# A change to a kernel

A Trainium2 kernel in raw Bass for eight cores. Each change is traced through the code before it is run; then its result is given, and at the end why.

## The inputs

From the reference program:

~~~python
kernel_name = 'mk_xattn_seq_d2_seqx_r2_32ed6f'
~~~

The reference program's inputs, by name, type and shape, before any split over the cores:

~~~text
x: float32 [16, 256, 512]
ctx_1024: float32 [16, 256, 512]
mask_Bx1x1xS2_if1: int32 [16, 1, 1, 256]
mask_Bx1xSxS2_if1: int32 [16, 1, 256, 256]
L0_xattn_wq: float32 [512, 1024]
L0_xattn_wk: float32 [512, 1024]
L0_xattn_wv: float32 [512, 1024]
L0_xattn_wo: float32 [1024, 512]
L0_xattn_norm_w: float32 [512]
L1_xattn_sa_wq: float32 [512, 512]
L1_xattn_sa_bq: float32 [512]
L1_xattn_sa_wk: float32 [512, 512]
L1_xattn_sa_bk: float32 [512]
L1_xattn_sa_wv: float32 [512, 512]
L1_xattn_sa_bv: float32 [512]
L1_xattn_sa_wo: float32 [512, 512]
L1_xattn_sa_bo: float32 [512]
L1_xattn_ca_wq: float32 [512, 512]
L1_xattn_ca_bq: float32 [512]
L1_xattn_ca_wk: float32 [512, 512]
L1_xattn_ca_bk: float32 [512]
L1_xattn_ca_wv: float32 [512, 512]
L1_xattn_ca_bv: float32 [512]
L1_xattn_ca_wo: float32 [512, 512]
L1_xattn_ca_bo: float32 [512]
L1_xattn_ffn_w1: float32 [2048, 512]
L1_xattn_ffn_b1: float32 [2048]
L1_xattn_ffn_w2: float32 [512, 2048]
L1_xattn_ffn_b2: float32 [512]
L1_xattn_ln1_g: float32 [512]
L1_xattn_ln1_b: float32 [512]
L1_xattn_ln2_g: float32 [512]
L1_xattn_ln2_b: float32 [512]
L1_xattn_ln3_g: float32 [512]
L1_xattn_ln3_b: float32 [512]
~~~

## The kernel

This version passes the check below. Parts that the changes do not touch are left out, as marked.

~~~python
from contextlib import ExitStack
import concourse.bass as bass
from concourse import mybir
ALU = mybir.AluOpType
ACT = mybir.ActivationFunctionType
AX = mybir.AxisListType
F32 = mybir.dt.float32
F32R = mybir.dt.float32r
I32 = mybir.dt.int32
P = 128
D = 512
S = 256
H = 16
B = 2
CORES = 8
KC = D // P
TB = S // P
UF = 256
CU = UF // P
PIECE = KC * UF
LO = PIECE
F = 2048
NG = F // UF
RMS_EPS = 1e-6
LN_EPS = 1e-5
MASKED = -1e30
RSQRT_SEED = float(0x5F3759DF)
RSQRT_STEPS = 3
RSQRT_OPS = 2 + 4 * RSQRT_STEPS
L0, SA, CA, FFN = range(4)
HEAD = {L0: 64, SA: 32, CA: 32}
HU = {n: UF // d for n, d in HEAD.items()}
ITEMS = ([(L0, 0, 0), (L0, 0, 1), (L0, 1, 0), (L0, 1, 1), (L0, 2, 0), (L0, 3, 0), (L0, 2, 1), (L0, 3, 1)]
         + [(layer, u, b) for layer in (SA, CA) for b in range(B) for u in range(H * 32 // UF)])
NI = len(ITEMS)
G0 = [sum(HU[ITEMS[m][0]] for m in range(i)) for i in range(NI + 1)]
NH = G0[NI]
UNIT = [{L0: 0, SA: 4, CA: 6}[layer] + u for layer, u, _ in ITEMS]
KINDS = ("q", "k", "v", "wo")
def last_item(layer, b):
    return max(i for i in range(NI) if ITEMS[i][0] == layer and ITEMS[i][2] == b)
def first_of_unit(i):
    return i == UNIT.index(UNIT[i])
def item_of(g):
    return max(i for i in range(NI) if G0[i] <= g)
W_NAMES = [(kind, n) for n in range(8) for kind in KINDS] + [(f, g) for g in range(NG) for f in ("w1", "w2")]
NEARLY = 6
EARLY = 2
NSPLIT = 4
FILL = 6
FIRST_LOADS = "p0 p1 p2 p3 cols p4 x0 p5 p6 p7 x1"
PLAN = """
# ... lines 53 to 166 left out
LAYER_NAME = {"sa": SA, "ca": CA, "ffn": FFN}
HEAD_STAGES = {"s": "scores", "e": "exp", "t": "tr", "a": "att", "f": "fill"}
def entry(token):
    name, _, part = token.lstrip("+*").partition(".")
    half = name[-1] if name[-1] in "ab" else ""
    name = name[:len(name) - len(half)]
    kind = name.rstrip("0123456789")
    n = name[len(kind):]
    if token[0] in "+*":
        return ("piece", (kind + n, int(part)) if part else (kind, int(n)))
    if half:
        return ("job", (kind, int(n)), "ab".index(half))
    if kind in HEAD_STAGES:
        return (HEAD_STAGES[kind], int(n))
    if kind == "wo":
        return ("job", ("wo", int(n), int(part)), None)
    if kind == "nv":
        return ("job", ("nv", int(n)), None)
    if kind in LAYER_NAME:
        return ("job", ("xT", LAYER_NAME[kind], int(n), int(part)), None)
    if kind == "ln":
        return ("ln", part, int(n))
    if kind == "res":
        return ("res", LAYER_NAME[part[:-1]], int(part[-1]))
    if kind == "m":
        return ("merge", int(n), int(part))
    if kind == "zero":
        return ("zero", int(n), int(part))
    if kind == "mask":
        return ("mask", LAYER_NAME[part[:-1]], int(part[-1]))
    return (kind, int(n))
SCHEDULE = [entry(token) for token in PLAN.split()]
JOBS = []
# ... lines 200 to 202 left out
JOB = {name: n for n, name in enumerate(JOBS)}
JOB_HI = {}
for _n, _name in enumerate(JOBS):
    JOB_HI[_name] = sum(x[0] not in ("wo", "nv") for x in JOBS[:_n + 1])
PIECES = [e[1] for e in SCHEDULE if e[0] == "piece"]
NPC = len(PIECES)
NSTAGE = 3
WARM_UP = 40
DVE_LO = {entry(token)[1] for token in PLAN.split() if token[0] == "*"}
LN_LAST = 5
LAST_OPS = 4
SPLIT = set(PIECES[:NSPLIT])
def hi_count(p, half):
    return sum(2 if x in SPLIT else 1 for x in PIECES[:p]) + (half + 1 if PIECES[p] in SPLIT else 1)
def lo_count(name, half=1):
    mine = [x for x in PIECES if (x in DVE_LO) == (name in DVE_LO)]
    return sum(2 if x in SPLIT else 1 for x in mine[:mine.index(name)]) + (half + 1 if name in SPLIT else 1)
def pack_row_groups(layer):
    return P // HEAD[layer]
def pack_count(i, r):
    per = {L0: 0, SA: 3, CA: 3}
    return sum(per[ITEMS[m][0]] for m in range(i + 1) if r < pack_row_groups(ITEMS[m][0]))
PARTS = ((0, 0), (0, 1), (1, 0))
def matmul3(pe, out, lhs, rhs, first, last):
    for n, (a, b) in enumerate(PARTS):
        mm = pe.matmul(out, lhs[a], rhs[b], start=first and n == 0, stop=last and n == 2)
    return mm
def rsqrt_ops(eng, v, r, t, chain):
    chain(eng.tensor_scalar(r.bitcast(I32), v.bitcast(I32), -0.5, RSQRT_SEED, ALU.mult, ALU.add))
    chain(eng.tensor_scalar(v, v, -0.5, None, ALU.mult))
    for _ in range(RSQRT_STEPS):
        chain(eng.tensor_tensor(t, r, r, ALU.mult))
        chain(eng.tensor_tensor(t, t, v, ALU.mult))
        chain(eng.tensor_scalar(t, t, 1.5, None, ALU.add))
        chain(eng.tensor_tensor(r, r, t, ALU.mult))
def chain_on(eng, s, base):
    done = [0]
    def chain(ins):
        done[0] += 1
        ins.then_inc(s, 1)
        eng.wait_ge(s, base + done[0])
    return chain
def wait_from(eng, s, n):
    if n > 0:
        eng.wait_ge(s, n)
COL_NW = 0
COL_BIAS = {(layer, kind): KC + (3 * n + m) * KC for n, layer in enumerate((SA, CA)) for m, kind in enumerate("qkv")}
COL_B1 = KC + 6 * KC
NCOL = COL_B1 + F // P
def decoder(nc, x, acts, w, cols, rows, mask_k, mask_qk, out):
    with ExitStack() as ctx:
        def sb(name, shape, dt=F32):
            return ctx.enter_context(nc.sbuf_tensor(name, shape, dt))
        def ps(name):
            return ctx.enter_context(nc.psum_tensor(name, [P, 512], F32))
        def sem(name):
            return ctx.enter_context(nc.semaphore(name))
        ring = sb("ring", [P, 2, 4, 2 * PIECE], F32R)
        S_W = 2 * PIECE
        V_AT = 4 * S_W
        V_W = {layer: HU[layer] * P for layer in HEAD}
        region = sb("region", [P, V_AT + TB * V_W[SA]], F32R)
# ... lines 265 to 267 left out
        pT = [sb(f"pT_{n}", [P, 2, TB, S], F32R) for n in ("hi", "lo")]
        oT = [sb(f"oT_{n}", [P, CU, S], F32R) for n in ("hi", "lo")]
        probs = sb("probs", [P, 3, TB, S])
        X = [sb(f"x{b}", [P, TB, D]) for b in range(B)]
# ... lines 272 to 284 left out
        rstd = sb("rstd", [P, B, TB])
        rtmp = sb("rtmp", [P, B, TB])
        stats = sb("stats", [P, TB, 6])
        mv = sb("mv", [P, TB, 2])
        ve = sb("ve", [P, TB])
        root = sb("root", [P, TB + 1])
        shift = sb("shift", [P, 1])
        rs = sb("rs", [P, TB])
        ntmp = sb("ntmp", [P, TB])
        early = pack[:, 0, 0:2 * PIECE].rearrange("p (n m c t) -> p n m c t", n=2, m=EARLY, c=CU)
        def hidden_parts(m):
            return [early[:, part, m] if m < EARLY else pT[part][:, m % 2] for part in range(2)]
        def hidden_raw(m):
            return mask_raw[:, :, :].bitcast(F32) if m < EARLY else probs[:, m % 2, :, :]
        scores_ps = [ps("scores0"), ps("scores1")]
        probsT_ps = [ps("probsT0"), ps("probsT1")]
        out_ps = [ps("out0"), ps("out1")]
        job_ps = [ps("job0"), ps("job1")]
        y_ps = [scores_ps, probsT_ps]
# ... lines 304 to 315 left out
        s_job = sem("s_job")
# ... lines 317 to 329 left out
        s_merged = sem("s_merged")
# ... lines 331 to 337 left out
        s_y = sem("s_y")
        s_yadd = sem("s_yadd")
        s_bn = sem("s_bn")
        s_stats = sem("s_stats")
        s_ln = sem("s_ln")
        s_rs = sem("s_rs")
        s_center = sem("s_center")
        s_normed = sem("s_normed")
        s_last = sem("s_last")
        s_sqrt = sem("s_sqrt")
        s_last_gain = sem("s_last_gain")
        s_last_shift = sem("s_last_shift")
        s_fin = sem("s_fin")
        stages = [(stage[:, n, :], s_w[n]) for n in range(NSTAGE)] + [
            (rows_sb[:, :, :, :].rearrange("p n r f -> p (n r f)")[:, n * PIECE:(n + 1) * PIECE], s_early[n])
            for n in range(NEARLY - NSTAGE)]
        def stage_of(p):
            if p < NEARLY:
                return *stages[p], 16
            return *stages[p % NSTAGE], 16 * ((p - NEARLY) // NSTAGE + 2)
        def S_view(n):
            return [region[:, n * S_W + part * LO:n * S_W + part * LO + PIECE].rearrange("p (c t) -> p c t", c=KC)
                    for part in range(2)]
        def source(kind, i):
            layer, _, b = ITEMS[i]
            if layer == L0:
                return 2 * b + (kind != "q")
            return 1 if layer == CA and kind != "q" else 0
        def v_windows(i):
            layer = ITEMS[i][0]
            size = TB * V_W[layer]
            if layer == L0:
                at = V_AT + i % 2 * size
            else:
                at = V_AT if i % 2 else 2 * S_W
            return region[:, at:at + size].rearrange("p (t w) -> p t w", t=TB)
        def v_columns(part, i, side=None):
            flat = v_windows(i).rearrange("p t (c w) -> p (t c) w", c=CU)
            if HEAD[ITEMS[i][0]] == 64:
                cols = flat.rearrange("p g (x e) -> p g x e", e=64)
                return cols[:, :, 0:4:3] if part == 0 else cols[:, :, 1:3]
            cols = flat.rearrange("p g (x e) -> p g x e", e=32)
            if part == 0:
                return cols[:, :, 0:16:5]
            return cols[:, :, 2:8:5] if side == 0 else cols[:, :, 8:14:5]
        def ring_slot(kind, n):
            return ring[:, n % 2, KINDS.index(kind), :]
# ... lines 385 to 389 left out
        FFN_ORDER = [(f, g) for g in range(NG) for f in ("w1", "w2")]
        def piece_dest(name):
            kind, n = name
            if kind in ("xT", "cT", "cT2"):
                at = 2 * n if kind == "xT" else 2 * n + 1 if kind == "cT" else 1
                flat = region[:, at * S_W:(at + 1) * S_W]
            elif kind in KINDS:
                flat = ring_slot(kind, n)
            else:
                flat = ffn_places[FFN_ORDER.index(name)]
            return [flat[:, part * LO:part * LO + PIECE] for part in range(2)]
        def wide(flat, name):
            return flat.rearrange("p (c f) -> p c f", c=CU if name[0] in ("wo", "w2") else KC)
        def weights(name):
            return [wide(x, name) for x in piece_dest(name)]
        def qk_view(i):
            if ITEMS[i][0] == L0:
                return pack[:, i % 2, 0:4 * CU * S].rearrange("p (n c t) -> p n c t", n=4, c=CU)
            return nat
        def pack_view(i):
            return pack[:, i % 2, :].rearrange("p (n h t) -> p n h t", n=2, h=8)
        def wait_packed(eng, i):
            for r in range(pack_row_groups(ITEMS[i][0])):
                eng.wait_ge(s_pack[r], 16 * pack_count(i, r))
# ... lines 414 to 445 left out
        def wait_weights(eng, name, half=1):
            eng.wait_ge(s_wlo_dve if name in DVE_LO else s_wlo_pool, lo_count(name, half))
        def ln_batch(k):
            return k % 2
        block = ctx.enter_context(nc.Block())
        @block.sync
        def _(sp):
            def load_piece(p):
                if p >= NEARLY:
                    before = p - NSTAGE if p >= NEARLY + NSTAGE else p - NEARLY
                    wait_weights(sp, PIECES[before])
                kind, n = PIECES[p]
                if kind in ("xT", "cT", "cT2"):
                    src = acts[n, 0 if kind == "xT" else 1]
                else:
                    src = w[W_NAMES.index((kind, n))]
                place, loaded, _ = stage_of(p)
                sp.dma_start(place, src).then_inc(loaded, 16)
            def load_mask(layer, b):
                if layer == SA:
                    sp.dma_start(mask_raw[:, :, :], mask_qk[b, 0].rearrange("(t p) k -> p t k", p=P)).then_inc(s_m, 16)
                else:
                    sp.dma_start(mask_raw[:, 0, :], mask_k[b, 0, 0].partition_broadcast(P)).then_inc(s_m, 16)
            def load_rows(n):
                sp.dma_start(rows_sb[:, n % 2, :, :], rows[n].partition_broadcast(P)).then_inc(s_rows[n % 2], 16)
# ... lines 471 to 482 left out
            for e in SCHEDULE:
# ... lines 484 to 487 left out
                elif e == ("scores", G0[4]):
                    for name in PIECES[NSTAGE:NEARLY]:
                        wait_weights(sp, name)
                    load_rows(0)
                    load_rows(1)
                    sp.wait_ge(s_sumsq, B)
                    load_mask(*masks.pop(0))
                elif e[0] == "mask" and masks:
                    sp.wait_ge(s_mask, 4 - len(masks))
                    load_mask(*masks.pop(0))
                elif e[0] == "job" and e[2] == 1 and e[1][0] in "qk":
# ... lines 499 to 505 left out
                    if layer == L0 or not both:
                        continue
                    sp.wait_ge(s_job_done, JOB[e[1]] + 1)
                    wait_from(sp, s_scores, G0[i - 1] if i >= 2 else 0)
                    for r in range(pack_row_groups(layer)):
                        src = nat[r * d:(r + 1) * d, :, :, :]
# ... lines 512 to 514 left out
                        for a, b in moves:
                            sp.dma_start(a.bitcast(F32), b.bitcast(F32)).then_inc(s_pack[r], 16)
                elif e[:2] == ("ln", "stats") and e[2] == 2:
                    sp.wait_ge(s_fin, 2 * TB)
                    load_rows(2)
                elif e[:2] == ("ln", "scale") and e[2] >= 4:
                    b = ln_batch(e[2])
                    for t in range(TB):
                        if e[2] < LN_LAST:
                            sp.wait_ge(s_fin, TB * e[2] + t + 1)
                        elif t == 0:
                            sp.wait_ge(s_last_shift, 1)
                        else:
                            sp.wait_ge(s_fin, TB * e[2] + 1)
                        sp.dma_start(out_v[b, :, t], X[b][:, t, :]).then_inc(s_store, 16)
            sp.wait_ge(s_store, 16 * B * TB)
        @block.tensor
        def _(pe):
            def transposes(bank, tiles):
                for n, tile in enumerate(tiles):
                    tr = pe.transpose(bank[:, n * P:(n + 1) * P], tile, ident[:, :])
                return tr
            def job(name, half):
# ... lines 538 to 587 left out
                elif kind == "xT":
# ... lines 589 to 591 left out
                    else:
                        pe.wait_ge(s_fin, TB * (2 * (layer - CA) + b + 1))
                    mm = transposes(bank, [X[b][:, t, c * P:(c + 1) * P] for c in (2 * n2, 2 * n2 + 1)
                                           for t in range(TB)])
                else:
# ... lines 597 to 609 left out
                    if half == 0:
                        return
                mm.then_inc(s_job, 1)
            def ffn_tile(n, t):
                b, g = divmod(n, NG)
                wt = weights(("w2", g))
                for c in range(CU):
                    mm = matmul3(pe, y_ps[b][t][:, :], [s[:, c, t * P:(t + 1) * P] for s in hidden_parts(n)],
                                 [s[:, c, :] for s in wt], g == 0 and c == 0, g == NG - 1 and c == CU - 1)
                mm.then_inc(s_y, 1)
            def ffn_out(n):
                b, g = divmod(n, NG)
                pe.wait_ge(s_job_done, JOB[("h", n)] + 1)
                if b == 0:
                    wait_weights(pe, ("w2", g))
                if g == 0:
                    if b == 0:
                        pe.wait_ge(s_exp, NH)
                    else:
                        pe.wait_ge(s_pT_lo, NH)
                if n == 2 * NG - 2:
                    ffn_tile(n, 0)
                elif n == 2 * NG - 1:
                    ffn_tile(n, 0)
                    for m in (n - 1, n):
                        ffn_tile(m, 1)
                else:
                    for t in range(TB):
                        ffn_tile(n, t)
            def scores_of_two(g, i, c):
                if c == 0:
                    pe.wait_ge(s_job_done, max(JOB[("q", i)], JOB[("k", i)]) + 1)
                wait_from(pe, s_exp, g)
                qk = qk_view(i)
                for t in range(TB):
                    for n, (a, b) in enumerate(PARTS):
                        for r in range(2):
# ... lines 647 to 649 left out
                            if t == TB - 1 and n == 2:
                                mm.then_inc(s_scores, 1)
            def scores(g):
                i = item_of(g)
# ... lines 654 to 666 left out
                for t in range(TB):
                    into = bank[:, t * S:(t + 1) * S]
                    mm = pe.matmul(into, pk[0:96, 0, slot, t * P:(t + 1) * P], pk[0:96, 1, slot, :],
                                   start=True, stop=True)
                mm.then_inc(s_scores, 1)
            def transpose_probs(g):
                pe.wait_ge(s_exp, g + 1)
                wait_from(pe, s_pT_lo, g - 1)
                transposes(probsT_ps[g % 2], [probs[:, g % 3, t, kb * P:(kb + 1) * P] for kb in range(TB)
                                              for t in range(TB)]).then_inc(s_probsT, 1)
# ... lines 677 to 694 left out
            def fill(n):
                for _ in range(FILL):
                    if n % 2:
                        pe.matmul(out_ps[1][:, 0:P], ident[:, :].bitcast(F32R), ident[:, :].bitcast(F32R),
                                  start=True, stop=True)
                    else:
                        transposes(out_ps[1], [ident[:, :]])
# ... lines 702 to 716 left out
        def xT_dest(name):
            _, layer, b, n = name
            return [s[:, 2 * n:2 * n + 2, :] for s in S_view(3 * b if layer == FFN else 0)]
        def two(bank):
            return bank[:, :].rearrange("p (c t) -> p c t", c=2)
        def v_bank(bank, i):
            return bank[:, :].rearrange("p (g x e) -> p g x e", g=TB * CU, e=HEAD[ITEMS[i][0]])
        def both_sides(c):
            for side in range(2):
                here, there = slice(64 * side, 64 * side + 64), slice(64 - 64 * side, 128 - 64 * side)
                yield here, out_ps[c][here, side * S:(side + 1) * S], out_ps[c][there, side * S:(side + 1) * S]
        def bias_col(layer, kind, i, c):
            at = COL_BIAS[(layer, kind)] + ITEMS[i][1] * CU + c
            return cols_sb[:, at:at + 1]
        @block.scalar
        def _(act):
# ... lines 733 to 751 left out
            def job(name):
                kind = name[0]
                if kind in ("wo", "nv"):
                    return
                n = JOB[name]
                bank = job_ps[n % 2]
                act.wait_ge(s_job, n + 1)
                if kind in ("q", "k"):
                    i = name[1]
                    layer = ITEMS[i][0]
                    if layer == L0:
                        wait_from(act, s_scores, G0[i - 1] if i >= 2 else 0)
                    elif ITEMS[i - 1][0] != L0:
                        wait_packed(act, i - 1)
                    hi = qk_view(i)[:, 0 if kind == "q" else 2, :, :]
                    if layer == L0:
                        ins = act.activation(hi, two(bank), ACT.Copy)
                    else:
                        for c in range(CU):
                            ins = act.activation(hi[:, c, :], bank[:, c * S:(c + 1) * S], ACT.Identity,
                                                 bias=bias_col(layer, kind, i, c))
                elif kind == "v":
                    i = name[1]
                    wait_from(act, s_pv, G0[i - 1] if i >= 2 else 0)
                    if ITEMS[i][0] != L0:
                        act.wait_ge(s_zero, 2 if i % 2 == 0 else 4)
                    ins = act.activation(v_columns(0, i), v_bank(bank, i), ACT.Copy)
                elif kind == "xT":
                    ins = act.activation(xT_dest(name)[0], two(bank), ACT.Copy)
                else:
                    m = name[1]
                    g = m % NG
                    if m < EARLY:
                        act.wait_ge(s_scores, G0[NI - 1])
                        act.wait_ge(s_mask, 2 * B)
                        if m:
                            act.wait_ge(s_job_done, JOB[("h", m - 1)] + 1)
                    elif m < EARLY + 2:
                        act.wait_ge(s_probsT, NH - 1 + m % 2)
                        act.wait_ge(s_pv, NH - 1 + m % 2)
                    else:
                        act.wait_ge(s_y, 2 * (m - 1))
                        act.wait_ge(s_job_done, JOB[("h", m - 2)] + 1)
                    for c in range(CU):
                        b1 = cols_sb[:, COL_B1 + g * CU + c:COL_B1 + g * CU + c + 1]
                        act.activation(hidden_raw(m)[:, c, :], bank[:, c * S:(c + 1) * S], ACT.Relu, bias=b1)
                        ins = act.activation(hidden_parts(m)[0][:, c, :], bank[:, c * S:(c + 1) * S], ACT.Relu, bias=b1)
                ins.then_inc(s_job_hi, 1)
# ... lines 800 to 812 left out
            def probsT_hi(g):
                act.wait_ge(s_probsT, g + 1)
                wait_from(act, s_pv, g - 1)
                act.activation(pT[0][:, g % 2, :, :], two(probsT_ps[g % 2]), ACT.Copy).then_inc(s_pT_hi, 1)
            def take_low(i, c):
                act.wait_ge(s_pv, (G0[i] * (1 - c) + G0[i + 1] * (1 + c)) // 2)
                wait_from(act, s_merged, CU * (i - 1) + c + 1 if i else 0)
                for here, _, low in both_sides(c):
                    ins = act.activation(o_low[here, c, :], low, ACT.Copy)
                ins.then_inc(s_low, 1)
            def unit_output(i):
                layer = ITEMS[i][0]
                act.wait_ge(s_job_done, JOB[("nv", i)] + 1)
                if i:
                    act.wait_ge(s_job, JOB[("wo", i - 1, TB - 1)] + 1)
                if layer == L0:
                    ins = act.activation(oT[0][:, :, :], o_sum[:, i % 2, :, :], ACT.Copy)
                else:
                    for c in range(CU):
                        ins = act.activation(oT[0][:, c, :], o_sum[:, i % 2, c, :], ACT.Identity,
                                             bias=bias_col(layer, "v", i, c))
                ins.then_inc(s_o_hi, 1)
            def last_roots(k):
                act.activation(root[:, TB:TB + 1], ident[:, 0:1], ACT.Sqrt)
                for t in range(TB):
                    act.wait_ge(s_last, t * (LAST_OPS + 1) + 1)
                    act.activation(root[:, t:t + 1], ve[:, t:t + 1], ACT.Sqrt, scale=-2.0).then_inc(s_sqrt, 1)
                    if t == 0:
                        act.wait_ge(s_last, LAST_OPS + 1)
                        y = X[ln_batch(k)][:, 0, :]
                        act.activation(y, y, ACT.Identity, bias=shift[:, 0:1], scale=rs[:, 0:1]).then_inc(s_normed, 1)
            p = 0
            for e in SCHEDULE:
                if e[0] == "piece":
                    piece_hi(p)
                    p += 1
                elif e[0] == "job" and e[2] != 0:
# ... lines 850 to 860 left out
        def piece_lo(eng, p, done):
# ... lines 862 to 876 left out
            else:
                if name in SPLIT:
                    first = slice(0, PIECE // 2)
                    eng.tensor_tensor(lo[:, first], raw[:, first], hi[:, first], ALU.subtract).then_inc(done, 1)
                    eng.wait_ge(s_whi, hi_count(p, 1))
                rest = slice(PIECE // 2 if name in SPLIT else 0, PIECE)
                ins = eng.tensor_tensor(lo[:, rest], raw[:, rest], hi[:, rest], ALU.subtract)
            ins.then_inc(done, 1)
        LN_OPS = 1 + RSQRT_OPS
        def ln_row(k, n):
            return rows_sb[:, (k // 2) % 2, n, :]
        def wait_rows(eng, layer):
            n = layer - SA
            eng.wait_ge(s_rows[n % 2], 16 * (n // 2 + 1))
        @block.gpsimd
        def _(pool):
            pool.memset(ident[:, :], 0.0).then_inc(s_ident, 1)
            pool.wait_ge(s_ident, 1)
            pool.affine_select(out=ident[:, :].bitcast(F32R), in_=ident[:, :], compare_op=ALU.not_equal, fill=1.0,
                               base=0, pattern=[[-1, P]], channel_multiplier=1).then_inc(s_ident, 1)
            def inverse_rms(b):
                pool.wait_ge(s_sumsq, b + 1)
                rsqrt_ops(pool, sumsq[:, b, :], rstd[:, b, :], rtmp[:, b, :], chain_on(pool, s_rms, b * RSQRT_OPS))
            def residual(layer, b):
                wait_rows(pool, layer)
                pool.wait_ge(s_job, JOB[("xT", layer, b, 1)] + 1)
                row = rows_sb[:, (layer - SA) % 2, 0, :].unsqueeze(1).to_broadcast([P, TB, D])
                pool.tensor_tensor(X[b][:, :, :], X[b][:, :, :], row, ALU.add).then_inc(s_res, 1)
            def spread_inverse(i):
                layer = ITEMS[i][0]
                pool.wait_ge(s_inv, i + 1)
                if i:
                    pool.wait_ge(s_job, JOB[("nv", i - 1)] + 1)
                pool.tensor_copy(inv_rep[:, :].rearrange("p (t h e) -> p t h e", t=TB, e=HEAD[layer]),
                                 inv_sum[:, i % 2, :, 0:HU[layer]].unsqueeze(3).to_broadcast([P, TB, HU[layer], HEAD[layer]])
                                 ).then_inc(s_inv_rep, 1)
            def zero(buf, t):
                if buf == 0:
                    pool.wait_ge(s_job, JOB[("v", 7)] + 1)
                    pool.wait_ge(s_job, JOB[("q", 7)] + 1)
                else:
                    pool.wait_ge(s_pv, G0[8])
                pool.memset(v_windows(8 + buf)[:, t, :].bitcast(F32), 0.0).then_inc(s_zero, 1)
            def ln_rsqrt(k):
                chain = chain_on(pool, s_ln, k * LN_OPS)
                pool.wait_ge(s_stats, k + 1)
                wait_from(pool, s_fin, TB * k)
                chain(pool.tensor_scalar(ve[:, :], mv[:, :, 1], LN_EPS, None, ALU.add))
                rsqrt_ops(pool, ve[:, :], rs[:, :], ntmp[:, :], chain)
                pool.sem_inc(s_rs, 1)
            def finish_first_tile(k):
                y = X[ln_batch(k)][:, 0, :]
                wait_rows(pool, SA + k // 2)
                pool.wait_ge(s_normed, 1)
                pool.tensor_tensor(y, y, ln_row(k, 1), ALU.mult).then_inc(s_last_gain, 1)
                pool.wait_ge(s_last_gain, 1)
                pool.tensor_tensor(y, y, ln_row(k, 2), ALU.add).then_inc(s_last_shift, 1)
            p = 0
            for e in SCHEDULE:
                if e[0] == "piece":
                    if e[1] not in DVE_LO:
                        piece_lo(pool, p, s_wlo_pool)
                    p += 1
                elif e[0] == "rms":
                    inverse_rms(e[1])
                elif e[0] == "rep":
                    spread_inverse(e[1])
                elif e[0] == "res":
                    residual(e[1], e[2])
                elif e[0] == "zero":
                    zero(e[1], e[2])
                elif e[0] == "ln" and e[1] == "rsqrt":
                    if e[2] == LN_LAST:
                        finish_first_tile(e[2])
                    else:
                        ln_rsqrt(e[2])
        @block.vector
        def _(dve):
            def job(name):
                kind = name[0]
                n = JOB[name]
                bank = job_ps[n % 2]
                if kind == "wo":
                    _, i, t = name
                    layer, u, b = ITEMS[i]
                    y = X[b][:, t, :]
                    if layer == L0:
                        dve.wait_ge(s_x[b], 16)
                    elif t == 0:
                        dve.wait_ge(s_res, 2 * (layer - SA) + b + 1)
                    dve.wait_ge(s_job, n + 1)
                    dve.wait_ge(s_job_done, n)
                    dve.tensor_tensor(y, y, bank[:, :], ALU.add).then_inc(s_job_done, 1)
                    return
                if kind == "nv":
                    i = name[1]
                    dve.wait_ge(s_merged, CU * (i + 1))
                    dve.wait_ge(s_job, n + 1)
                    dve.wait_ge(s_job_done, n)
                    dve.tensor_tensor(o_sum[:, i % 2, :, :], two(bank), o_sum[:, i % 2, :, :], ALU.mult).then_inc(s_job_done, 1)
                    return
                dve.wait_ge(s_job_hi, JOB_HI[name])
                if kind in ("q", "k"):
                    i = name[1]
                    layer = ITEMS[i][0]
                    at = 0 if kind == "q" else 2
                    hi, lo = qk_view(i)[:, at, :, :], qk_view(i)[:, at + 1, :, :]
                    if layer == L0:
                        ins = dve.tensor_tensor(lo, two(bank), hi, ALU.subtract)
                    else:
                        for c in range(CU):
                            ins = dve.scalar_tensor_tensor(out=lo[:, c, :], in0=bank[:, c * S:(c + 1) * S],
                                                           scalar=bias_col(layer, kind, i, c), in1=hi[:, c, :],
                                                           op0=ALU.add, op1=ALU.subtract)
                elif kind == "v":
                    i = name[1]
                    if ITEMS[i][0] == L0:
                        ins = dve.tensor_tensor(v_columns(1, i), v_bank(bank, i), v_columns(0, i), ALU.subtract)
                    else:
                        for side in range(2):
                            heads = slice(2 * side, 2 * side + 2)
                            ins = dve.tensor_tensor(v_columns(1, i, side), v_bank(bank, i)[:, :, heads],
                                                    v_columns(0, i)[:, :, heads], ALU.subtract)
                elif kind == "xT":
                    hi, lo = xT_dest(name)
                    ins = dve.tensor_tensor(lo, two(bank), hi, ALU.subtract)
                else:
                    hi, lo = hidden_parts(name[1])
                    ins = dve.tensor_tensor(lo, hidden_raw(name[1]), hi, ALU.subtract)
                ins.then_inc(s_job_done, 1)
            def sum_squares(b):
                dve.wait_ge(s_x[b], 16)
                wait_from(dve, s_sumsq, b)
                for t, unused in enumerate((mask_add[:, :, :], mask_raw[:, :, :].bitcast(F32))):
                    squares = unused.rearrange("p t s -> p (t s)")
                    ins = dve.tensor_tensor_reduce(out=squares, in0=X[b][:, t, :], in1=X[b][:, t, :], scale=1.0 / D,
                                                   scalar=RMS_EPS, op0=ALU.mult, op1=ALU.add,
                                                   accum_out=sumsq[:, b, t:t + 1])
                ins.then_inc(s_sumsq, 1)
            def convert_mask(layer, b):
                n = 2 * (layer - SA) + b
                dve.wait_ge(s_m, 16 * (n + 1))
                wait_from(dve, s_max, G0[8 + 2 * n])
                mt = TB if layer == SA else 1
                dve.tensor_scalar(mask_add[:, 0:mt, :], mask_raw[:, 0:mt, :], 0.0, MASKED, ALU.is_equal,
                                  ALU.mult).then_inc(s_mask, 1)
                dve.wait_ge(s_mask, n + 1)
            def maxima(g):
# ... lines 1025 to 1027 left out
                if layer == L0:
                    if g in (0, G0[1]):
                        dve.wait_ge(s_rms, (b + 1) * RSQRT_OPS)
                    dve.wait_ge(s_scores, g + 1)
                    dve.tensor_reduce(raw_max[:, hb, :], two(bank), AX.X, ALU.max, negate=True).then_inc(s_rawmax, 1)
                    dve.wait_ge(s_rawmax, g + 1)
                    dve.tensor_tensor(neg_max[:, hb, :], raw_max[:, hb, :], rstd[:, b, :], ALU.mult).then_inc(s_max, 1)
                    return
                dve.wait_ge(s_scores, g + 1)
# ... lines 1037 to 1042 left out
            def inverse(i):
                heads = HU[ITEMS[i][0]]
                dve.wait_ge(s_exp, G0[i + 1])
                wait_from(dve, s_inv_rep, i - 1)
                dve.reciprocal(inv_sum[:, i % 2, :, 0:heads], row_sum[:, i % 2, :, 0:heads]).then_inc(s_inv, 1)
            def probsT_lo(g):
                dve.wait_ge(s_pT_hi, g + 1)
                dve.tensor_tensor(pT[1][:, g % 2, :, :], two(probsT_ps[g % 2]), pT[0][:, g % 2, :, :],
                                  ALU.subtract).then_inc(s_pT_lo, 1)
            def merge(i, c):
                dve.wait_ge(s_low, CU * i + c + 1)
                wait_from(dve, s_o, i - 1)
                for here, high, _ in both_sides(c):
                    ins = dve.tensor_tensor(o_sum[here, i % 2, c, :], high, o_low[here, c, :], ALU.add)
                ins.then_inc(s_merged, 1)
            def unit_output(i):
                layer = ITEMS[i][0]
                dve.wait_ge(s_o_hi, i + 1)
                if layer == L0:
                    ins = dve.tensor_tensor(oT[1][:, :, :], o_sum[:, i % 2, :, :], oT[0][:, :, :], ALU.subtract)
                else:
                    for c in range(CU):
                        ins = dve.scalar_tensor_tensor(out=oT[1][:, c, :], in0=o_sum[:, i % 2, c, :],
                                                       scalar=bias_col(layer, "v", i, c), in1=oT[0][:, c, :],
                                                       op0=ALU.add, op1=ALU.subtract)
                ins.then_inc(s_o, 1)
            def add_ffn(b, t):
                dve.wait_ge(s_y, TB * ((b + 1) * NG - 1) + t + 1 if b == 0 else TB * (2 * NG - 1 + t))
                dve.tensor_tensor(X[b][:, t, :], X[b][:, t, :], y_ps[b][t][:, :], ALU.add).then_inc(s_yadd, 1)
                dve.wait_ge(s_yadd, TB * b + t + 1)
            def ln_stats(k):
                b = ln_batch(k)
                wait_from(dve, s_center, k)
                wait_from(dve, s_rs, k)
                if k >= 4:
                    dve.wait_ge(s_res, 4 + b + 1)
                if k == LN_LAST:
                    last_norm(k)
                    return
                for t in range(TB):
                    if k < 4:
                        dve.wait_ge(s_job_done, JOB[("wo", last_item(SA + k // 2, b), t)] + 1)
                    else:
                        add_ffn(b, t)
                    dve.bn_stats(stats[:, t, :], X[b][:, t, :]).then_inc(s_bn, 1)
                dve.wait_ge(s_bn, TB * (k + 1))
                for t in range(TB):
                    ins = dve.bn_aggr(mv[:, t, :], stats[:, t, :])
                ins.then_inc(s_stats, 1)
            def last_norm(k):
                wait_rows(dve, SA + k // 2)
                dve.wait_ge(s_fin, TB * k)
                for t in range(TB):
                    y = X[ln_batch(k)][:, t, :]
                    add_ffn(ln_batch(k), t)
                    dve.bn_stats(stats[:, t, :], y).then_inc(s_bn, 1)
                    dve.wait_ge(s_bn, TB * k + t + 1)
                    dve.bn_aggr(mv[:, t, :], stats[:, t, :]).then_inc(s_stats, 1)
                    dve.wait_ge(s_stats, k + t + 1)
                    chain = chain_on(dve, s_last, t * (LAST_OPS + 1))
                    v, r, h = ve[:, t:t + 1], rs[:, t:t + 1], ntmp[:, t:t + 1]
                    chain(dve.tensor_scalar(v, mv[:, t, 1:2], LN_EPS, -0.5, ALU.add, ALU.mult))
                    if t == TB - 1:
                        dve.scalar_tensor_tensor(out=y, in0=y, scalar=mv[:, t, 0:1], in1=ln_row(k, 1),
                                                 op0=ALU.subtract, op1=ALU.mult).then_inc(s_center, 1)
                    dve.wait_ge(s_sqrt, t + 1)
                    chain(dve.reciprocal(r, root[:, t:t + 1]))
                    chain(dve.scalar_tensor_tensor(out=h, in0=r, scalar=r, in1=v, op0=ALU.mult, op1=ALU.mult))
                    chain(dve.scalar_tensor_tensor(out=r, in0=h, scalar=1.5, in1=r, op0=ALU.add, op1=ALU.mult))
                    if t == 0:
                        dve.scalar_tensor_tensor(out=shift[:, 0:1], in0=mv[:, 0, 0:1], scalar=-1.0, in1=r,
                                                 op0=ALU.mult, op1=ALU.mult).then_inc(s_last, 1)
                dve.wait_ge(s_center, k + 1)
                dve.scalar_tensor_tensor(out=y, in0=y, scalar=r, in1=ln_row(k, 2),
                                         op0=ALU.mult, op1=ALU.add).then_inc(s_fin, 1)
            def ln_center(k):
                wait_rows(dve, SA + k // 2)
                dve.wait_ge(s_stats, k + 1)
                for t in range(TB):
                    y = X[ln_batch(k)][:, t, :]
                    ins = dve.scalar_tensor_tensor(out=y, in0=y, scalar=mv[:, t, 0:1], in1=ln_row(k, 1),
                                                   op0=ALU.subtract, op1=ALU.mult)
                ins.then_inc(s_center, 1)
            def ln_scale(k):
                dve.wait_ge(s_rs, k + 1)
                dve.wait_ge(s_center, k + 1)
                for t in range(TB):
                    y = X[ln_batch(k)][:, t, :]
                    dve.scalar_tensor_tensor(out=y, in0=y, scalar=rs[:, t:t + 1], in1=ln_row(k, 2),
                                             op0=ALU.mult, op1=ALU.add).then_inc(s_fin, 1)
            p = 0
            for e in SCHEDULE:
# ... lines 1135 to 1163 left out
def build_program(nc, shapes):
    args = {name: nc.dram_tensor(f"in_{name}", shape, mybir.dt.from_np(dtype), kind="ExternalInput").ap()
            for name, (shape, dtype) in shapes.items()}
    out = nc.dram_tensor("out", shapes["x"][0], F32, kind="ExternalOutput").ap()
    decoder(nc, args["x"], args["acts"], args["w"], args["cols"], args["rows"], args["mask_k"], args["mask_qk"], out)
# ... lines 1169 to 1173 left out
    def by_rows(m, chunks):
        return m.reshape(chunks, P, -1).transpose(1, 0, 2).reshape(P, -1)
    def column(v):
        return v.reshape(-1, P).T
# ... lines 1178 to 1190 left out
    cols = np.concatenate([column(a["L0_xattn_norm_w"])]
                          + [column(a[f"L1_xattn_{t}_b{k}"]) for t in ("sa", "ca") for k in "qkv"]
                          + [column(a["L1_xattn_ffn_b1"])], axis=1)
# ... lines 1194 to 1196 left out
    for core in range(CORES):
# ... lines 1198 to 1209 left out
~~~

## The check

Each version is built for the chip and then run in the instruction-level simulator with its race detector on. The run must end, and the outputs must be finite and agree with the reference within bounds. A version can fail by a data race, a semaphore race, a deadlock, NaN or inf, wrong values, a read of memory that it has not written, or a refusal by the build. The simulator fills memory that was never written with NaN and refuses most reads of bytes that still belong to an earlier tile.

## Change 1, to the kernel above

~~~diff
--- before.py
+++ after.py
@@ -211,6 +211,7 @@
 DVE_LO = {entry(token)[1] for token in PLAN.split() if token[0] == "*"}
 LN_LAST = 5
 LAST_OPS = 4
+LAST_SPLIT = 3
 SPLIT = set(PIECES[:NSPLIT])
 def hi_count(p, half):
     return sum(2 if x in SPLIT else 1 for x in PIECES[:p]) + (half + 1 if PIECES[p] in SPLIT else 1)
@@ -288,12 +289,21 @@
         mv = sb("mv", [P, TB, 2])
         ve = sb("ve", [P, TB])
         root = sb("root", [P, TB + 1])
-        shift = sb("shift", [P, 1])
         rs = sb("rs", [P, TB])
         ntmp = sb("ntmp", [P, TB])
         early = pack[:, 0, 0:2 * PIECE].rearrange("p (n m c t) -> p n m c t", n=2, m=EARLY, c=CU)
+        spare = region[:, 0:S_W].rearrange("p (n m c t) -> p n m c t", n=2, m=2, c=CU)
+        def hidden_place(m):
+            if m < EARLY:
+                return "early", m % 2
+            return "spare" if m >= NG + 2 and m % 4 >= 2 else "pT", m % 2
+        def hidden_before(m):
+            return max((n for n in range(m) if hidden_place(n) == hidden_place(m)), default=None)
         def hidden_parts(m):
-            return [early[:, part, m] if m < EARLY else pT[part][:, m % 2] for part in range(2)]
+            places = {"early": [early[:, part, m % 2] for part in range(2)],
+                      "pT": [pT[part][:, m % 2] for part in range(2)],
+                      "spare": [spare[:, part, m % 2] for part in range(2)]}
+            return places[hidden_place(m)[0]]
         def hidden_raw(m):
             return mask_raw[:, :, :].bitcast(F32) if m < EARLY else probs[:, m % 2, :, :]
         scores_ps = [ps("scores0"), ps("scores1")]
@@ -342,11 +352,9 @@
         s_ln = sem("s_ln")
         s_rs = sem("s_rs")
         s_center = sem("s_center")
-        s_normed = sem("s_normed")
         s_last = sem("s_last")
         s_sqrt = sem("s_sqrt")
-        s_last_gain = sem("s_last_gain")
-        s_last_shift = sem("s_last_shift")
+        s_y_half = sem("s_y_half")
         s_fin = sem("s_fin")
         stages = [(stage[:, n, :], s_w[n]) for n in range(NSTAGE)] + [
             (rows_sb[:, :, :, :].rearrange("p n r f -> p (n r f)")[:, n * PIECE:(n + 1) * PIECE], s_early[n])
@@ -520,12 +528,7 @@
                 elif e[:2] == ("ln", "scale") and e[2] >= 4:
                     b = ln_batch(e[2])
                     for t in range(TB):
-                        if e[2] < LN_LAST:
-                            sp.wait_ge(s_fin, TB * e[2] + t + 1)
-                        elif t == 0:
-                            sp.wait_ge(s_last_shift, 1)
-                        else:
-                            sp.wait_ge(s_fin, TB * e[2] + 1)
+                        sp.wait_ge(s_fin, TB * e[2] + t + 1)
                         sp.dma_start(out_v[b, :, t], X[b][:, t, :]).then_inc(s_store, 16)
             sp.wait_ge(s_store, 16 * B * TB)
         @block.tensor
@@ -613,9 +616,15 @@
             def ffn_tile(n, t):
                 b, g = divmod(n, NG)
                 wt = weights(("w2", g))
-                for c in range(CU):
-                    mm = matmul3(pe, y_ps[b][t][:, :], [s[:, c, t * P:(t + 1) * P] for s in hidden_parts(n)],
-                                 [s[:, c, :] for s in wt], g == 0 and c == 0, g == NG - 1 and c == CU - 1)
+                halves = 2 if n == 2 * NG - 1 and t == TB - 1 else 1
+                for h in range(halves):
+                    cols = slice(h * D // halves, (h + 1) * D // halves)
+                    for c in range(CU):
+                        mm = matmul3(pe, y_ps[b][t][:, cols], [s[:, c, t * P:(t + 1) * P] for s in hidden_parts(n)],
+                                     [s[:, c, cols] for s in wt], g == 0 and c == 0,
+                                     g == NG - 1 and c == CU - 1 and h == halves - 1)
+                    if h < halves - 1:
+                        mm.then_inc(s_y_half, 1)
                 mm.then_inc(s_y, 1)
             def ffn_out(n):
                 b, g = divmod(n, NG)
@@ -627,12 +636,11 @@
                         pe.wait_ge(s_exp, NH)
                     else:
                         pe.wait_ge(s_pT_lo, NH)
-                if n == 2 * NG - 2:
+                if n >= 2 * NG - LAST_SPLIT:
                     ffn_tile(n, 0)
-                elif n == 2 * NG - 1:
-                    ffn_tile(n, 0)
-                    for m in (n - 1, n):
-                        ffn_tile(m, 1)
+                    if n == 2 * NG - 1:
+                        for m in range(2 * NG - LAST_SPLIT, 2 * NG):
+                            ffn_tile(m, 1)
                 else:
                     for t in range(TB):
                         ffn_tile(n, t)
@@ -790,7 +798,11 @@
                         act.wait_ge(s_probsT, NH - 1 + m % 2)
                         act.wait_ge(s_pv, NH - 1 + m % 2)
                     else:
-                        act.wait_ge(s_y, 2 * (m - 1))
+                        before = hidden_before(m)
+                        if before is None:
+                            act.wait_ge(s_job, JOB[("h", NG - 1)] + 1)
+                        else:
+                            act.wait_ge(s_y, TB * (before + 1))
                         act.wait_ge(s_job_done, JOB[("h", m - 2)] + 1)
                     for c in range(CU):
                         b1 = cols_sb[:, COL_B1 + g * CU + c:COL_B1 + g * CU + c + 1]
@@ -835,12 +847,8 @@
             def last_roots(k):
                 act.activation(root[:, TB:TB + 1], ident[:, 0:1], ACT.Sqrt)
                 for t in range(TB):
-                    act.wait_ge(s_last, t * (LAST_OPS + 1) + 1)
+                    act.wait_ge(s_last, t * LAST_OPS + 1)
                     act.activation(root[:, t:t + 1], ve[:, t:t + 1], ACT.Sqrt, scale=-2.0).then_inc(s_sqrt, 1)
-                    if t == 0:
-                        act.wait_ge(s_last, LAST_OPS + 1)
-                        y = X[ln_batch(k)][:, 0, :]
-                        act.activation(y, y, ACT.Identity, bias=shift[:, 0:1], scale=rs[:, 0:1]).then_inc(s_normed, 1)
             p = 0
             for e in SCHEDULE:
                 if e[0] == "piece":
@@ -924,13 +932,6 @@
                 chain(pool.tensor_scalar(ve[:, :], mv[:, :, 1], LN_EPS, None, ALU.add))
                 rsqrt_ops(pool, ve[:, :], rs[:, :], ntmp[:, :], chain)
                 pool.sem_inc(s_rs, 1)
-            def finish_first_tile(k):
-                y = X[ln_batch(k)][:, 0, :]
-                wait_rows(pool, SA + k // 2)
-                pool.wait_ge(s_normed, 1)
-                pool.tensor_tensor(y, y, ln_row(k, 1), ALU.mult).then_inc(s_last_gain, 1)
-                pool.wait_ge(s_last_gain, 1)
-                pool.tensor_tensor(y, y, ln_row(k, 2), ALU.add).then_inc(s_last_shift, 1)
             p = 0
             for e in SCHEDULE:
                 if e[0] == "piece":
@@ -945,11 +946,8 @@
                     residual(e[1], e[2])
                 elif e[0] == "zero":
                     zero(e[1], e[2])
-                elif e[0] == "ln" and e[1] == "rsqrt":
-                    if e[2] == LN_LAST:
-                        finish_first_tile(e[2])
-                    else:
-                        ln_rsqrt(e[2])
+                elif e[0] == "ln" and e[1] == "rsqrt" and e[2] != LN_LAST:
+                    ln_rsqrt(e[2])
         @block.vector
         def _(dve):
             def job(name):
@@ -1067,7 +1065,7 @@
                                                        op0=ALU.add, op1=ALU.subtract)
                 ins.then_inc(s_o, 1)
             def add_ffn(b, t):
-                dve.wait_ge(s_y, TB * ((b + 1) * NG - 1) + t + 1 if b == 0 else TB * (2 * NG - 1 + t))
+                dve.wait_ge(s_y, TB * (NG - 1) + t + 1 if b == 0 else TB * 2 * NG - LAST_SPLIT)
                 dve.tensor_tensor(X[b][:, t, :], X[b][:, t, :], y_ps[b][t][:, :], ALU.add).then_inc(s_yadd, 1)
                 dve.wait_ge(s_yadd, TB * b + t + 1)
             def ln_stats(k):
@@ -1089,32 +1087,42 @@
                 for t in range(TB):
                     ins = dve.bn_aggr(mv[:, t, :], stats[:, t, :])
                 ins.then_inc(s_stats, 1)
+            def last_half(b, y, h):
+                cols = slice(h * D // 2, (h + 1) * D // 2)
+                if h == 0:
+                    dve.wait_ge(s_y_half, 1)
+                else:
+                    dve.wait_ge(s_y, TB * 2 * NG)
+                dve.tensor_tensor(y[:, cols], y[:, cols], y_ps[b][TB - 1][:, cols], ALU.add).then_inc(s_yadd, 1)
+                dve.wait_ge(s_yadd, TB * (b + 1) + h)
+                dve.bn_stats(stats[:, h, :], y[:, cols]).then_inc(s_bn, 1)
             def last_norm(k):
+                b = ln_batch(k)
                 wait_rows(dve, SA + k // 2)
                 dve.wait_ge(s_fin, TB * k)
                 for t in range(TB):
-                    y = X[ln_batch(k)][:, t, :]
-                    add_ffn(ln_batch(k), t)
-                    dve.bn_stats(stats[:, t, :], y).then_inc(s_bn, 1)
-                    dve.wait_ge(s_bn, TB * k + t + 1)
-                    dve.bn_aggr(mv[:, t, :], stats[:, t, :]).then_inc(s_stats, 1)
+                    y = X[b][:, t, :]
+                    if t == 0:
+                        add_ffn(b, t)
+                        dve.bn_stats(stats[:, t, :], y).then_inc(s_bn, 1)
+                    else:
+                        last_half(b, y, 0)
+                        last_half(b, y, 1)
+                    dve.wait_ge(s_bn, TB * k + 1 + 2 * t)
+                    dve.bn_aggr(mv[:, t, :], stats[:, 0:t + 1, :]).then_inc(s_stats, 1)
                     dve.wait_ge(s_stats, k + t + 1)
-                    chain = chain_on(dve, s_last, t * (LAST_OPS + 1))
+                    chain = chain_on(dve, s_last, t * LAST_OPS)
                     v, r, h = ve[:, t:t + 1], rs[:, t:t + 1], ntmp[:, t:t + 1]
                     chain(dve.tensor_scalar(v, mv[:, t, 1:2], LN_EPS, -0.5, ALU.add, ALU.mult))
-                    if t == TB - 1:
-                        dve.scalar_tensor_tensor(out=y, in0=y, scalar=mv[:, t, 0:1], in1=ln_row(k, 1),
-                                                 op0=ALU.subtract, op1=ALU.mult).then_inc(s_center, 1)
+                    dve.scalar_tensor_tensor(out=y, in0=y, scalar=mv[:, t, 0:1], in1=ln_row(k, 1),
+                                             op0=ALU.subtract, op1=ALU.mult).then_inc(s_center, 1)
                     dve.wait_ge(s_sqrt, t + 1)
                     chain(dve.reciprocal(r, root[:, t:t + 1]))
                     chain(dve.scalar_tensor_tensor(out=h, in0=r, scalar=r, in1=v, op0=ALU.mult, op1=ALU.mult))
                     chain(dve.scalar_tensor_tensor(out=r, in0=h, scalar=1.5, in1=r, op0=ALU.add, op1=ALU.mult))
-                    if t == 0:
-                        dve.scalar_tensor_tensor(out=shift[:, 0:1], in0=mv[:, 0, 0:1], scalar=-1.0, in1=r,
-                                                 op0=ALU.mult, op1=ALU.mult).then_inc(s_last, 1)
-                dve.wait_ge(s_center, k + 1)
-                dve.scalar_tensor_tensor(out=y, in0=y, scalar=r, in1=ln_row(k, 2),
-                                         op0=ALU.mult, op1=ALU.add).then_inc(s_fin, 1)
+                    dve.wait_ge(s_center, k + t + 1)
+                    dve.scalar_tensor_tensor(out=y, in0=y, scalar=r, in1=ln_row(k, 2),
+                                             op0=ALU.mult, op1=ALU.add).then_inc(s_fin, 1)
             def ln_center(k):
                 wait_rows(dve, SA + k // 2)
                 dve.wait_ge(s_stats, k + 1)
~~~

### Trace

1. The diff in order.
   - `LAST_SPLIT = 3` is a new constant. `shift` goes.
   - `spare` is a view of `region[:, 0:S_W]`, with `hidden_place`, `hidden_before` and a new `hidden_parts`.
   - `s_normed`, `s_last_gain` and `s_last_shift` go; `s_y_half` comes.
   - SP's store waits become uniform `s_fin` counts.
   - `ffn_tile` splits its last tile into two column halves. `ffn_out` defers tile 1 of three units.
   - ACT's hidden job waits on the previous user of the place. `last_roots` loses its normalisation.
   - Pool loses `finish_first_tile`.
   - DVE: `add_ffn` counts change, `last_half` is new, and `last_norm` centres and scales both tiles alike.

2. Size and shape of `spare`. PIECE = 4·256 = 1024 and S_W = 2048. The view has n=2, m=2, c=2, t=256, which is 2048 elements, so it fits exactly. `spare[:, part, m % 2]` is [P, 2, 256], the same shape as `pT[part][:, m % 2]`. No SBUF is added.

3. Places by number, with NG = 8. Units 0 and 1 use early; 2 to 9 use pT; 10 and 11 use spare; 12 and 13 use pT; 14 and 15 use spare. Can unit 10 overwrite live data? `spare` is `S_view(0)`, the FFN input of batch 0 (`3 * b`, b=0). Its last reader is job h 7. For m=10 and 11 `hidden_before` is None, so ACT runs `act.wait_ge(s_job, JOB[("h", NG - 1)] + 1)`. Batch 1 uses `S_view(3)` at 6144, the V windows start at 2·S_W or V_AT, and `spare` ends at 2048. DVE's lo half follows ACT through `s_job_hi`. The reuse is ordered.

4. Reuse waits against the `s_y` sequence. Units 0 to 12 give two each, reaching 26. Then tile 0 of 13, 14 and 15 give 27, 28 and 29; tile 1 of 13, 14 and 15 give 30, 31 and 32.
   - m=4: before 2, wait 6, as before the change.
   - m=9: before 7, wait 16.
   - m=12: before 8, wait 18. m=13: before 9, wait 20.
   - m=14: before 10, wait 22. m=15: before 11, wait 24.
   
   All are at most 26, so every one is reached before the deferred group. At the end 13 is in pT 1, 14 in spare 0 and 15 in spare 1, so the three deferred operands do not collide. `hidden_raw` still has two buffers, and `s_job_done` of h m−2 covers DVE's read.

5. Counts in `add_ffn`. For b=0: 14+t+1 = 15, 16, unchanged. For b=1, t=0: 32−3 = 29, exactly tile 0 of unit 15. After that PE writes only `y_ps[1][1]`, so the read of `y_ps[1][0]` meets no later matmul.

6. DVE counts in `last_norm`, k=5.
   - `s_yadd`: 3 for t=0, then `TB * (b + 1) + h` = 4 and 5.
   - `s_bn`: base 10; waits 11 and 13, with one and then two more increments.
   - `s_stats`: waits 6 and 7. `s_center`: five earlier, then waits 6 and 7.
   - `s_last`: four chained ops per tile, bases 0 and 4; ACT waits 1 and 5. `s_sqrt`: 1 and 2.
   - `s_fin`: 10 before, then 11 and 12; SP waits 11 and 12.
   
   All agree.

7. Data in `last_norm`. Tile 1 rewrites `stats[:, 0, :]` only after the `s_stats` wait for tile 0's `bn_aggr`. `stats[:, 0:t + 1, :]` for t=1 aggregates two equal 256-column groups, so the mean and variance cover 512 columns. The second half's add touches other columns than the first half's `bn_stats`. The centre step follows the `s_bn` and `s_stats` waits, and the final step the `s_center` wait and the chain wait on `r`. Inside `last_norm`, `h` is ntmp; `last_half` has its own `h`.

8. Removed blocks. The Pool and ACT work on tile 0 is replaced by DVE's centre and scale, and SP's `s_fin` wait of 11 covers the result. The deleted names have no remaining user in the printed lines. `last_norm` keeps its own `wait_rows`.

9. The split tile: n=15, t=1, so halves = 2. For h=0, `cols` is 0:256 and six matmuls write `y_ps[1][1][:, 0:256]`; the last carries `mm.then_inc(s_y_half, 1)`. For h=1 six more write `y_ps[1][1][:, 256:512]`, then `s_y` reaches 32. The start flag is false at g=7, so the accumulators of both halves survive, and the sums are right. `stop` is false on the first half; the Trainium skill's PSUM page says `last_mm` behaves as 0x0, and that hardware allows a synchronised read of a partial sum. Two increments on one matmul do not arise, because `s_y_half` goes on h=0's last and `s_y` on h=1's.

10. Who reads during h=1? DVE: `dve.wait_ge(s_y_half, 1)`, then `dve.tensor_tensor(y[:, cols], y[:, cols], y_ps[b][TB - 1][:, cols], ALU.add)` on columns 0:256. Do the two halves share a bank? `ps` allocates `[P, 512]` F32, 2048 bytes per partition, which is one bank, and `y_ps[1][1]` is `probsT_ps[1]`. Columns 0:256 and 256:512 are therefore in the same bank and in all four quadrants.
    
    PE has no wait between h=0's last matmul and h=1's first; the loop goes straight on. DVE is released by the completion of h=0's last matmul, while h=1's six matmuls follow on PE. Nothing orders DVE's read with those writes. The PSUM page says a TensorE write and a VectorE access to one bank and quadrant at once raise `PSUM_COLLISION`, disjoint columns included.

11. Could DVE always be too late? By then tile 0's normalisation may still occupy DVE, since it was released at 29, with tiles 30, 31 and the first half of 32 still to run. That is a matter of timing, not an ordering. The other printed readers avoid this form: `add_ffn` at 29 reads a bank PE has finished, and hidden jobs have DVE read `hidden_raw` rather than the bank ACT reads.

12. Operands: DVE takes one PSUM input and one SBUF input, and Pool gains no PSUM access. Parts of `attend`, `exps` and `scores` are left out, but no changed line depends on them.

13. Weighing. The place reuse, the semaphore counts and the arithmetic close. The one access left unordered is DVE's read of the first half of `y_ps[1][1]` against PE's writes to the second half of the same bank. No wrong sum, hang or build refusal precedes it. The forecast is a PSUM bank conflict reported as a data race; the remaining doubt is whether the detector compares only the bytes, which are disjoint.

Verdict before the run: it fails with a data race (chance of passing: 25 in 100).

### Result

The version failed with a data race.

~~~text
PsumBankConflict: PSUM bank conflict (core 0): DVE READ(probsT1) and the earlier PE WRITE(probsT1) both use PSUM bank 3, partitions 0-31, and nothing orders them: the earlier instruction is PE instruction #3190 and engine DVE is only synchronized with PE instructions through #3184.
Prior Instruction I-4240 :  PE Matmult out=[dt.float32@probsT1_set+256:[[512, 128], [1, 256]]] in=[dt.float32r@region_set+8960:[[10240, 128], [1, 256]], dt.float32r@region_set+1920:[[10240, 128], [1, 128]]] start_tensor_calc=False stop_tensor_calc=True tile_size=(128, 128) tile_position=(0, 0)  update:S[s_y]++1
Current Instruction I-7316 : DVE TensorTensor wait:S[s_y_half]>=1 out=[dt.float32@x1_set+512:[[1024, 128], [1, 256]]] in=[dt.float32@x1_set+512:[[1024, 128], [1, 256]], dt.float32@probsT1_set:[[512, 128], [1, 256]]] op=AluOpType.add  update:S[s_yadd]++1
~~~

## Trying a fix

Step 10 found it: DVE I-7316, released by `s_y_half`, reads `probsT1`; PE I-4240 writes its offset 256 in bank 3. PE #3190 is the last of six matmuls after #3184. The repair gives the second half its own bank, `out_ps[0]`, for all eight units.

~~~diff
--- before.py
+++ after.py
@@ -617,12 +617,13 @@
                 b, g = divmod(n, NG)
                 wt = weights(("w2", g))
-                halves = 2 if n == 2 * NG - 1 and t == TB - 1 else 1
+                halves = 2 if b == 1 and t == TB - 1 else 1
                 for h in range(halves):
                     cols = slice(h * D // halves, (h + 1) * D // halves)
+                    bank = y_ps[b][t] if h == 0 else out_ps[0]
                     for c in range(CU):
-                        mm = matmul3(pe, y_ps[b][t][:, cols], [s[:, c, t * P:(t + 1) * P] for s in hidden_parts(n)],
+                        mm = matmul3(pe, bank[:, 0:D // halves], [s[:, c, t * P:(t + 1) * P] for s in hidden_parts(n)],
                                      [s[:, c, cols] for s in wt], g == 0 and c == 0,
-                                     g == NG - 1 and c == CU - 1 and h == halves - 1)
-                    if h < halves - 1:
+                                     g == NG - 1 and c == CU - 1)
+                    if n == 2 * NG - 1 and h < halves - 1:
                         mm.then_inc(s_y_half, 1)
                 mm.then_inc(s_y, 1)
@@ -1094,5 +1095,6 @@
                 else:
                     dve.wait_ge(s_y, TB * 2 * NG)
-                dve.tensor_tensor(y[:, cols], y[:, cols], y_ps[b][TB - 1][:, cols], ALU.add).then_inc(s_yadd, 1)
+                bank = y_ps[b][TB - 1] if h == 0 else out_ps[0]
+                dve.tensor_tensor(y[:, cols], y[:, cols], bank[:, 0:D // 2], ALU.add).then_inc(s_yadd, 1)
                 dve.wait_ge(s_yadd, TB * (b + 1) + h)
                 dve.bn_stats(stats[:, h, :], y[:, cols]).then_inc(s_bn, 1)
~~~

After `s_y_half`, PE writes only `out_ps[0]`, so DVE's first half is alone in `probsT1`. Each bank gets its own start and stop; `s_y` still ends at 32 and `s_y_half` at 1. Attention's readers of `out_ps[0]` precede `s_fin` 8, which PE awaits before batch 1's FFN input. `fill` touches only `out_ps[1]`. The remaining risk is a left-out use of `out_ps[0]` or of the region under `spare`, judged small. Chance of passing: 88 in 100.

The patched version passed the check.

The run confirms that separate banks cure the conflict; the patched version was not run on a chip. The early read of the first half stays. The price is `out_ps[0]`, held through batch 1's FFN, and twelve narrower matmuls in place of six for tile 1 of units 8 to 14. The forecast's order through `s_fin` 8 rests partly on left-out lines that choose that wait. No other printed place needs mending.

## Why change 1 failed

The rule is that a TensorE write and a VectorE read must be ordered, or lie in different banks or quadrants; disjoint columns do not help. It comes from the Trainium skill's PSUM page. Before the change DVE's add waited for `s_y` to count the whole tile, after PE's last write to that bank.

A chip could be harmed (not run): that page reports `PSUM_COLLISION` and wrong reads if the two accesses coincide.

The trace in hindsight. The forecast was right. Step 10 decided it, and what it states holds: one bank per `ps` tensor, `s_y_half` on the first half's last matmul, nothing ordering the next six writes.

Step 11's "with tiles 30, 31 and the first half of 32 still to run" rightly left lateness as timing. Step 13's doubt, "whether the detector compares only the bytes, which are disjoint", is settled: it reports the shared bank.

The counts of steps 5 and 6 hold, and the patched version keeps them. Step 12 mentions left-out lines, but the finding does not rest on them.

To carry over. When a matmul output tile is split so that another engine can read one part while TensorE may still be writing the other, check that the parts lie in different PSUM banks (or different quadrants), since disjoint columns of one bank still conflict.
